# A change to a kernel

A Trainium2 kernel in Tile. Each change is traced through the code before it is run; then its result is given, and at the end why.

## The inputs

The reference program's inputs, by name, type and shape:

~~~text
x: float32 [4, 512, 512]
ctx_1024: float32 [4, 512, 256]
L0_attn_Wqkv_w: float32 [4096, 512]
L0_attn_Wqkv_b: float32 [4096]
L0_attn_lambda_q1: float32 [128]
L0_attn_lambda_k1: float32 [128]
L0_attn_lambda_q2: float32 [128]
L0_attn_lambda_k2: float32 [128]
L0_attn_subln_w: float32 [256]
L0_attn_out_w: float32 [512, 2048]
L0_attn_out_b: float32 [512]
L0_xattn_in_proj_w: float32 [512, 256]
L0_xattn_conv_w: float32 [512, 1, 4]
L0_xattn_conv_b: float32 [512]
L0_xattn_x_proj_w: float32 [48, 512]
L0_xattn_dt_proj_w: float32 [512, 16]
L0_xattn_dt_proj_b: float32 [512]
L0_xattn_A_log: float32 [512, 16]
L0_xattn_D: float32 [512]
L0_ffn_sw1: float32 [256, 512]
L0_ffn_swg: float32 [256, 512]
L0_ffn_sw2: float32 [512, 256]
L0_ffn_rw1: float32 [16, 256, 128]
L0_ffn_rwg: float32 [16, 256, 128]
L0_ffn_rw2: float32 [16, 128, 256]
L0_ffn_Wg: float32 [16, 512]
L0_ffn_Wdown: float32 [128, 512]
L0_ffn_Wup: float32 [512, 128]
L0_ffn_biases: float32 [16]
~~~

## The kernel

This version passes the check below.

~~~python
import math
from contextlib import ExitStack
import concourse.bass as bass
import concourse.tile as tile
from concourse import mybir
from concourse.masks import make_causal_mask, make_identity
from concourse._compat import with_exitstack
F32 = mybir.dt.float32
AF = mybir.ActivationFunctionType
ALU = mybir.AluOpType
AX = mybir.AxisListType
PSUM = bass.MemoryType.PSUM
DRAM = bass.MemoryType.DRAM
P = 128
B, S, HID = 4, 512, 512
NT = S // P
NH, NG, HD = 8, 4, 128
LAMBDA_INIT = 0.8 - 0.6 * math.exp(-0.3 * 1)
EPS = 1e-5
CTX, DI, NST, DTR, KC = 256, 512, 16, 16, 4
ND = DI // P
LAT, FH, NE, SCALE = 128, 256, 16, 2.5
NEG = -1e30
AHEAD = 1200
PER_UNIT, PER_EXPERT = 54 / 160, 19 / 37
def hurried(tc, steps, ahead):
    while True:
        with tc.high_priority(offset=ahead):
            try:
                next(steps)
            except StopIteration:
                return
        yield
def beside(main, side, per_main):
    owed = 0.0
    for _ in main:
        owed += per_main
        while owed >= 1:
            next(side, None)
            owed -= 1
@with_exitstack
def decoder_kernel(
    ctx: ExitStack,
    tc: tile.TileContext,
    x, xT, ctxT,
    wqkvT, bqkv, bv, lam4, subln, owT, ob,
    inT, convw, convb, xpT, dtT, dtb, alog, dskip,
    sw1T, swgT, sw2T, rw1T, rwgT, rw2T, wgT, wdT, wuT, gbias,
    out,
):
    nc = tc.nc
    const = ctx.enter_context(tc.tile_pool(name="const", bufs=1))
    small = ctx.enter_context(tc.tile_pool(name="small", bufs=4))
    dram = ctx.enter_context(tc.tile_pool(name="scratch", bufs=1, space=DRAM))
    sp = ctx.enter_context(tc.tile_pool(name="scan", bufs=1))
    wk_ = ctx.enter_context(tc.tile_pool(name="work", bufs=2))
    wp = ctx.enter_context(tc.tile_pool(name="weights", bufs=1))
    ps_s = ctx.enter_context(tc.tile_pool(name="ps_s", bufs=3, space=PSUM))
    ps_t = ctx.enter_context(tc.tile_pool(name="ps_t", bufs=1, space=PSUM))
    ps_o = ctx.enter_context(tc.tile_pool(name="ps_o", bufs=1, space=PSUM))
    ps_m = ctx.enter_context(tc.tile_pool(name="ps_m", bufs=2, space=PSUM))
    ps_x = ctx.enter_context(tc.tile_pool(name="ps_x", bufs=1, space=PSUM))
    def load(pool, shape, src, tag, name=None, bufs=None):
        t = pool.tile(shape, F32, tag=tag, name=name or tag, bufs=bufs)
        nc.sync.dma_start(out=t, in_=src)
        return t
    ident = const.tile([P, P], F32, tag="ident", name="ident")
    make_identity(nc, ident)
    mhalf = const.tile([P, NT], F32, tag="mhalf", name="mhalf")
    nc.gpsimd.memset(mhalf, -0.5)
    one = const.tile([P, 1], F32, tag="one", name="one")
    nc.gpsimd.memset(one, 1.0)
    res = [const.tile([P, NT, HID], F32, tag=f"res{b}", name=f"res{b}") for b in range(B)]
    bc_d = [dram.tile([2, NST, S], F32, tag=f"bc{b}", name=f"bc_d{b}") for b in range(B)]
    y_d = [dram.tile([P, ND, S], F32, tag=f"y{b}", name=f"y_d{b}") for b in range(B)]
    w_dr = [dram.tile([NE, S], F32, tag=f"w{b}", name=f"w_dr{b}") for b in range(B)]
    das = [const.tile([P, 2, S], F32, tag=f"da{k}", name=f"da{k}") for k in range(3)]
    for t in das:
        nc.gpsimd.memset(t[:, 1, 0:1], 0.0)
    def layernorm(src, dst):
        st = small.tile([P, NT, 6], F32, tag="ln_st", name="ln_st")
        mv = small.tile([P, NT, 2], F32, tag="ln_mv", name="ln_mv")
        ve = small.tile([P, NT], F32, tag="ln_ve", name="ln_ve")
        rs = small.tile([P, NT], F32, tag="ln_rs", name="ln_rs")
        nb = small.tile([P, NT], F32, tag="ln_nb", name="ln_nb")
        for i in range(NT):
            nc.vector.bn_stats(out=st[:, i, :], in_=src[:, i, :])
            nc.vector.bn_aggr(out=mv[:, i, :], in_=st[:, i, :])
        nc.vector.tensor_scalar(ve, mv[:, :, 1], EPS, None, ALU.add)
        nc.gpsimd.tensor_tensor(rs, ve, mhalf, ALU.pow)
        nc.vector.scalar_tensor_tensor(nb, mv[:, :, 0], -1.0, rs, ALU.mult, ALU.mult)
        for i in range(NT):
            nc.scalar.activation(
                dst[:, i, :], src[:, i, :], AF.Identity, bias=nb[:, i : i + 1], scale=rs[:, i : i + 1]
            )
    def load_qkv(g):
        q = slice(g * 512, (g + 1) * 512)
        k = slice(2048 + g * 256, 2048 + (g + 1) * 256)
        v = slice(3072 + g * 256, 3072 + (g + 1) * 256)
        wk = load(wp, [P, 4, 256], wqkvT[:, k].rearrange("(c p) n -> p c n", p=P), "wk")
        wv = load(wp, [P, 4, 256], wqkvT[:, v].rearrange("(c p) n -> p c n", p=P), "wv")
        wq = load(wp, [P, 4, 512], wqkvT[:, q].rearrange("(c p) n -> p c n", p=P), "wq")
        return wq, wk, wv
    def load_ow(g):
        return load(wp, [P, 4, HID], owT[g * 512 : (g + 1) * 512, :].rearrange("(c p) n -> p c n", p=P), "ow")
    def load_xT(b):
        return load(wk_, [P, 4, S], xT[b].rearrange("(c p) t -> p c t", p=P), "t8", "xT", bufs=1)
    xT0 = load_xT(0)
    w0 = load_qkv(0)
    bq = load(const, [P, 32], bqkv, "bq")
    w_in = load(const, [P, 2, DI], inT.rearrange("(c p) n -> p c n", p=P), "w_in")
    cw = load(const, [P, ND, KC], convw, "cw")
    cb = load(const, [P, ND], convb, "cb")
    cT0 = load(sp, [P, 2, S], ctxT[0].rearrange("(c p) t -> p c t", p=P), "pair", "cT", bufs=2)
    bvb = load(const, [P, NG * 256], bv.partition_broadcast(P), "bvb")
    w_xp = load(const, [P, ND, 48], xpT.rearrange("(c p) n -> p c n", p=P), "w_xp")
    w_dt = load(const, [DTR, DI], dtT, "w_dt")
    db = load(const, [P, ND], dtb, "db")
    dsk = load(const, [P, ND], dskip, "dsk")
    a_neg = load(const, [P, ND, NST], alog, "a_neg")
    nc.scalar.activation(a_neg, a_neg, AF.Exp)
    nc.vector.tensor_scalar(a_neg, a_neg, -1.0, None, ALU.mult)
    sub = load(const, [P, 2], subln, "sub")
    nc.vector.tensor_scalar(sub, sub, 1.0 - LAMBDA_INIT, None, ALU.mult)
    lt = load(sp, [P, 4 * HD], lam4.partition_broadcast(P), "xm", "lt", bufs=2)
    lt = lt.rearrange("p (a c d) -> p a c d", a=2, c=2)
    lp = sp.tile([P, 2, HD], F32, tag="xm", name="lp", bufs=2)
    ls = const.tile([P, 2], F32, tag="ls", name="ls")
    nlam = const.tile([P, 1], F32, tag="nlam", name="nlam")
    nc.vector.tensor_tensor(lp, lt[:, :, 0, :], lt[:, :, 1, :], ALU.mult)
    nc.vector.tensor_reduce(ls, lp, AX.X, ALU.add)
    nc.scalar.activation(ls, ls, AF.Exp)
    nc.vector.tensor_tensor(nlam, ls[:, 1:2], ls[:, 0:1], ALU.subtract)
    nc.vector.tensor_scalar(nlam, nlam, -LAMBDA_INIT, None, ALU.add)
    mask = const.tile([P, S], F32, tag="mask", name="mask")
    nc.gpsimd.memset(mask[:, : S - P], 0.0)
    make_causal_mask(nc, mask[:, S - P :], NEG)
    obb = load(wk_, [P, HID], ob.partition_broadcast(P), "pT", "obb")
    for b in range(B):
        nc.sync.dma_start(out=res[b], in_=x[b].rearrange("(i p) d -> p i d", p=P))
        nc.gpsimd.tensor_tensor(res[b], res[b], obb.unsqueeze(1).to_broadcast([P, NT, HID]), ALU.add)
    qk_scale = HD ** -0.5
    def project_T(dst, w, n, xTb, col):
        ps = ps_m.tile([P, S], F32, tag="mm", name="ps_qk")
        for c in range(4):
            nc.tensor.matmul(
                ps, lhsT=w[:, c, n * P : (n + 1) * P], rhs=xTb[:, c, :], start=(c == 0), stop=(c == 3)
            )
        nc.scalar.activation(dst, ps, AF.Identity, bias=bq[:, col : col + 1])
    def attention():
        for g in range(NG):
            wq, wk, wv = w0 if g == 0 else load_qkv(g)
            ow = load_ow(g)
            for b in range(B):
                xTb = xT0 if g == 0 and b == 0 else load_xT(b)
                kT = wk_.tile([P, 2, S], F32, tag="kT", name="kT")
                for c in range(2):
                    project_T(kT[:, c, :], wk, c, xTb, 16 + g * 2 + c)
                v = wk_.tile([P, NT, 256], F32, tag="v", name="v")
                for i in range(NT):
                    ps = ps_m.tile([P, S], F32, tag="mm", name="ps_v")
                    for c in range(4):
                        nc.tensor.matmul(
                            ps[:, :256], lhsT=xTb[:, c, i * P : (i + 1) * P], rhs=wv[:, c, :],
                            start=(c == 0), stop=(c == 3),
                        )
                    nc.vector.tensor_tensor(
                        v[:, i, :], ps[:, :256], bvb[:, g * 256 : (g + 1) * 256], ALU.add
                    )
                yield
                qTs = []
                for hh in range(2):
                    qT = wk_.tile([P, 2, S], F32, tag="qT", name="qT")
                    for c in range(2):
                        project_T(qT[:, c, :], wq, hh * 2 + c, xTb, (g * 2 + hh) * 2 + c)
                    qTs.append(qT)
                oTs = []
                for hh in range(2):
                    qT = qTs[hh]
                    o = wk_.tile([P, NT, 256], F32, tag="o", name="o")
                    ms = small.tile([P, NT], F32, tag="ms", name="ms")
                    for i in range(NT):
                        w = (i + 1) * P
                        nm = small.tile([P, 2], F32, tag="nm", name="nm")
                        sm = small.tile([P, 2], F32, tag="sm", name="sm")
                        e = wk_.tile([P, 2, S], F32, tag="e", name="e")
                        for c in range(2):
                            s = ps_s.tile([P, S], F32, tag="s", name="s")
                            nc.tensor.matmul(
                                s[:, :w], lhsT=qT[:, c, i * P : w], rhs=kT[:, c, :w], start=True, stop=True
                            )
                            nc.vector.tensor_tensor_reduce(
                                out=e[:, c, :w], in0=s[:, :w], in1=mask[:, S - w :], scale=-qk_scale, scalar=3e38,
                                op0=ALU.add, op1=ALU.min, accum_out=nm[:, c : c + 1],
                            )
                            nc.scalar.activation(
                                e[:, c, :w], e[:, c, :w], AF.Exp, bias=nm[:, c : c + 1], scale=-1.0,
                                accum_out=sm[:, c : c + 1],
                            )
                        rl = small.tile([P, 2], F32, tag="rl", name="rl")
                        cf = small.tile([P, 1], F32, tag="cf", name="cf")
                        nc.vector.reciprocal(rl, sm)
                        nc.vector.scalar_tensor_tensor(
                            cf, sm[:, 0:1], nlam, rl[:, 1:2], ALU.mult, ALU.mult
                        )
                        nc.vector.scalar_tensor_tensor(
                            e[:, 0, :w], e[:, 1, :w], cf, e[:, 0, :w], ALU.mult, ALU.add
                        )
                        pt = ps_t.tile([P, S], F32, tag="tr", name="pt")
                        for j in range(i + 1):
                            nc.tensor.transpose(
                                pt[:, j * P : (j + 1) * P], e[:, 0, j * P : (j + 1) * P], ident
                            )
                        pT = wk_.tile([P, S], F32, tag="pT", name="pT")
                        nc.scalar.copy(pT[:, :w], pt[:, :w])
                        po = ps_o.tile([P, 256], F32, tag="po", name="po")
                        for j in range(i + 1):
                            nc.tensor.matmul(
                                po, lhsT=pT[:, j * P : (j + 1) * P], rhs=v[:, j, :],
                                start=(j == 0), stop=(j == i),
                            )
                        nc.scalar.activation(o[:, i, :], po, AF.Copy, scale=rl[:, 0:1])
                        sq = wk_.tile([P, 256], F32, tag="sq", name="sq", bufs=1)
                        nc.scalar.activation(sq, o[:, i, :], AF.Square, accum_out=ms[:, i : i + 1])
                        yield
                    rs = small.tile([P, NT], F32, tag="rs", name="rs")
                    nc.vector.tensor_scalar(ms, ms, 1.0 / 256, EPS, ALU.mult, ALU.add)
                    nc.gpsimd.tensor_tensor(rs, ms, mhalf, ALU.pow)
                    for i in range(NT):
                        nc.scalar.activation(o[:, i, :], o[:, i, :], AF.Copy, scale=rs[:, i : i + 1])
                    oT = wk_.tile([P, 2, S], F32, tag="oT", name="oT")
                    for c in range(2):
                        pt = ps_t.tile([P, S], F32, tag="tr", name="pt_o")
                        for i in range(NT):
                            nc.tensor.transpose(
                                pt[:, i * P : (i + 1) * P], o[:, i, c * P : (c + 1) * P], ident
                            )
                        nc.scalar.activation(oT[:, c, :], pt, AF.Copy, scale=sub[:, c : c + 1])
                    oTs.append(oT)
                for i in range(NT):
                    ps = ps_m.tile([P, HID], F32, tag="mm", name="ps_out")
                    for c in range(4):
                        nc.tensor.matmul(
                            ps, lhsT=oTs[c // 2][:, c % 2, i * P : (i + 1) * P], rhs=ow[:, c, :],
                            start=(c == 0), stop=(c == 3),
                        )
                    nc.vector.tensor_tensor(res[b][:, i, :], res[b][:, i, :], ps, ALU.add)
                if g == NG - 1:
                    layernorm(res[b], res[b])
                yield
    def scan():
        turn = 0
        for b in range(B):
            cT = cT0 if b == 0 else load(
                sp, [P, 2, S], ctxT[b].rearrange("(c p) t -> p c t", p=P), "pair", "cT", bufs=2
            )
            y = sp.tile([P, ND, S], F32, tag="y", name="y")
            dt = sp.tile([P, ND, S], F32, tag="dt", name="dt")
            du = sp.tile([P, ND, S], F32, tag="du", name="du")
            for d in range(ND):
                ps = ps_x.tile([P, S], F32, tag="x", name="ps_in")
                for c in range(2):
                    nc.tensor.matmul(
                        ps, lhsT=w_in[:, c, d * P : (d + 1) * P], rhs=cT[:, c, :], start=(c == 0), stop=(c == 1)
                    )
                xm = sp.tile([P, S + KC - 1], F32, tag="xm", name="xm", bufs=2)
                nc.gpsimd.memset(xm[:, : KC - 1], 0.0)
                nc.scalar.copy(xm[:, KC - 1 :], ps)
                cv = dt[:, d, :]
                nc.vector.tensor_scalar(
                    cv, xm[:, :S], cw[:, d, 0:1], cb[:, d : d + 1], ALU.mult, ALU.add
                )
                for k in range(1, KC):
                    nc.vector.scalar_tensor_tensor(
                        cv, xm[:, k : k + S], cw[:, d, k : k + 1], cv, ALU.mult, ALU.add
                    )
            yield
            nc.scalar.activation(du, dt, AF.Sigmoid)
            nc.gpsimd.tensor_tensor(y, dt, du, ALU.mult)
            ps = ps_x.tile([P, S], F32, tag="x", name="ps_x")
            for d in range(ND):
                nc.tensor.matmul(
                    ps[:48, :], lhsT=w_xp[:, d, :], rhs=y[:, d, :], start=(d == 0), stop=(d == ND - 1)
                )
            xd = sp.tile([48, S], F32, tag="xd", name="xd")
            nc.scalar.copy(xd, ps[:48, :])
            nc.sync.dma_start(out=bc_d[b].rearrange("t n l -> (t n) l"), in_=xd[DTR:48, :])
            yield
            low = []
            for d in range(ND):
                ps = ps_x.tile([P, S], F32, tag="x", name="ps_dt")
                nc.tensor.matmul(
                    ps, lhsT=w_dt[:, d * P : (d + 1) * P], rhs=xd[:DTR, :], start=True, stop=True
                )
                t = du[:, d, :]
                nc.scalar.activation(t, ps, AF.Abs, bias=db[:, d : d + 1])
                nc.vector.tensor_scalar(dt[:, d, :], ps, db[:, d : d + 1], 0.0, ALU.add, ALU.max)
                nc.scalar.activation(t, t, AF.Exp, scale=-1.0)
                if d % 2 == 0:
                    low.append(sp.tile([P, 2, S], F32, tag="h", name="lo", bufs=3))
                lo = low[-1][:, d % 2, :]
                nc.vector.tensor_scalar(lo, t, 1.0, -1.0, ALU.add, ALU.add)
                nc.vector.tensor_tensor(lo, t, lo, ALU.subtract)
            nc.scalar.activation(du, du, AF.Ln, bias=one)
            for d in range(ND):
                nc.gpsimd.tensor_tensor(du[:, d, :], du[:, d, :], low[d // 2][:, d % 2, :], ALU.add)
                nc.gpsimd.tensor_tensor(dt[:, d, :], dt[:, d, :], du[:, d, :], ALU.add)
                nc.gpsimd.tensor_tensor(du[:, d, :], dt[:, d, :], y[:, d, :], ALU.mult)
                nc.vector.tensor_scalar(y[:, d, :], y[:, d, :], dsk[:, d : d + 1], None, ALU.mult)
            for n in range(NST):
                bc = sp.tile([P, 2, S], F32, tag="pair", name="bc", bufs=2)
                nc.sync.dma_start(out=bc, in_=bc_d[b][:, n, :].partition_broadcast(P))
                for d in range(0, ND, 2):
                    h = sp.tile([P, 2, S], F32, tag="h", name="h", bufs=3)
                    nc.vector.tensor_tensor(
                        h, du[:, d : d + 2, :], bc[:, 0:1, :].to_broadcast([P, 2, S]), ALU.mult
                    )
                    da = das[turn % 3]
                    turn += 1
                    nc.scalar.activation(da[:, 0, :], dt[:, d, :], AF.Exp, scale=a_neg[:, d, n : n + 1])
                    nc.scalar.activation(
                        da[:, 1, 1:], dt[:, d + 1, 1:], AF.Exp, scale=a_neg[:, d + 1, n : n + 1]
                    )
                    hf = h.rearrange("p a t -> p (a t)")
                    nc.vector.tensor_tensor_scan(
                        hf, da.rearrange("p a t -> p (a t)"), hf, 0.0, ALU.mult, ALU.add
                    )
                    nc.vector.tensor_tensor(h, h, bc[:, 1:2, :].to_broadcast([P, 2, S]), ALU.mult)
                    nc.vector.tensor_tensor(y[:, d : d + 2, :], y[:, d : d + 2, :], h, ALU.add)
                yield
            nc.sync.dma_start(out=y_d[b], in_=y)
    def glu(pg, ph, dst):
        r = wk_.tile([P, S], F32, tag="e", name="relu")
        nc.scalar.activation(r, pg, AF.Relu)
        nc.scalar.activation(r, r, AF.Square)
        nc.vector.tensor_tensor(dst, r, ph, ALU.mult)
    def prologue(b):
        yb = load(wk_, [P, ND, S], y_d[b], "t8", "yb", bufs=1)
        for i in range(NT):
            sg = wk_.tile([P, HID], F32, tag="pT", name="sg")
            nc.scalar.activation(sg, res[b][:, i, :], AF.Sigmoid)
            nc.gpsimd.tensor_tensor(sg, sg, res[b][:, i, :], ALU.mult)
            nc.vector.tensor_tensor(yb[:, i, :], yb[:, i, :], sg, ALU.mult)
        for i in range(NT):
            pt = ps_t.tile([P, HID], F32, tag="tr", name="pt_y")
            for d in range(ND):
                nc.tensor.transpose(pt[:, d * P : (d + 1) * P], yb[:, d, i * P : (i + 1) * P], ident)
            nc.vector.tensor_tensor(res[b][:, i, :], res[b][:, i, :], pt, ALU.add)
        layernorm(res[b], res[b])
        x2T = wk_.tile([P, 4, S], F32, tag="t8", name="x2T", bufs=1)
        for c in range(4):
            pt = ps_t.tile([P, S], F32, tag="tr", name="pt_x")
            for i in range(NT):
                nc.tensor.transpose(pt[:, i * P : (i + 1) * P], res[b][:, i, c * P : (c + 1) * P], ident)
            nc.scalar.copy(x2T[:, c, :], pt)
        pl = ps_m.tile([P, S], F32, tag="mm", name="ps_gate")
        for i in range(NT):
            for c in range(4):
                nc.tensor.matmul(
                    pl[:, i * NE : (i + 1) * NE], lhsT=x2T[:, c, i * P : (i + 1) * P], rhs=w_g[:, c, :],
                    start=(c == 0), stop=(c == 3),
                )
        pr = small.tile([P, NT, NE], F32, tag="pr", name="pr")
        nc.scalar.activation(pr.rearrange("p i e -> p (i e)"), pl[:, : NT * NE], AF.Sigmoid)
        sc = small.tile([P, NT, NE], F32, tag="sc", name="sc")
        nc.vector.tensor_tensor(sc, pr, gb.unsqueeze(1).to_broadcast([P, NT, NE]), ALU.add)
        m8 = small.tile([P, NT, 8], F32, tag="m8", name="m8")
        rp = small.tile([P, NT, NE], F32, tag="rp", name="rp")
        for i in range(NT):
            nc.vector.max(out=m8[:, i, :], in_=sc[:, i, :])
            nc.vector.match_replace(
                out=rp[:, i, :], in_to_replace=m8[:, i, :], in_values=sc[:, i, :], imm_value=-3e38
            )
        nc.vector.tensor_tensor(rp, rp, sc, ALU.not_equal)
        nc.vector.tensor_tensor(pr, pr, rp, ALU.mult)
        sp_ = small.tile([P, NT], F32, tag="sp", name="sp")
        nc.vector.tensor_reduce(sp_, pr, AX.X, ALU.add)
        nc.vector.reciprocal(sp_, sp_)
        nc.vector.scalar_tensor_tensor(
            pr, pr, SCALE, sp_.unsqueeze(2).to_broadcast([P, NT, NE]), ALU.mult, ALU.mult
        )
        pt = ps_t.tile([P, S], F32, tag="tr", name="pt_w")
        for i in range(NT):
            nc.tensor.transpose(pt[:NE, i * P : (i + 1) * P], pr[:, i, :], ident)
        wT = wk_.tile([NE, S], F32, tag="sq", name="wT", bufs=1)
        nc.scalar.copy(wT, pt[:NE, :])
        nc.sync.dma_start(out=w_dr[b], in_=wT)
        ps = ps_m.tile([P, S], F32, tag="mm", name="ps_lat")
        for c in range(4):
            nc.tensor.matmul(ps, lhsT=w_d[:, c, :], rhs=x2T[:, c, :], start=(c == 0), stop=(c == 3))
        xl = wk_.tile([P, S], F32, tag="kT", name="xl")
        nc.scalar.copy(xl, ps)
        sh = wk_.tile([P, 2, S], F32, tag="v", name="sh")
        for k in range(2):
            pg = ps_s.tile([P, S], F32, tag="s", name="pg_s")
            for c in range(4):
                nc.tensor.matmul(
                    pg, lhsT=w_sg[:, c, k * P : (k + 1) * P], rhs=x2T[:, c, :], start=(c == 0), stop=(c == 3)
                )
            ph = ps_s.tile([P, S], F32, tag="s", name="ph_s")
            for c in range(4):
                nc.tensor.matmul(
                    ph, lhsT=w_s1[:, c, k * P : (k + 1) * P], rhs=x2T[:, c, :], start=(c == 0), stop=(c == 3)
                )
            glu(pg, ph, sh[:, k, :])
        return xl, sh
    sc_steps = scan()
    beside(hurried(tc, attention(), AHEAD), sc_steps, PER_UNIT)
    w_g = load(wp, [P, 4, NE], wgT.rearrange("(c p) n -> p c n", p=P), "w_g")
    gb = load(wp, [P, NE], gbias.partition_broadcast(P), "gb")
    w_d = load(wp, [P, 4, LAT], wdT.rearrange("(c p) n -> p c n", p=P), "w_d")
    w_sg = load(wp, [P, 4, FH], swgT.rearrange("(c p) n -> p c n", p=P), "wk", "w_sg")
    w_s1 = load(wp, [P, 4, FH], sw1T.rearrange("(c p) n -> p c n", p=P), "wv", "w_s1")
    w_s2 = load(wp, [P, 2, HID], sw2T.rearrange("(c p) n -> p c n", p=P), "wq", "w_s2")
    w_u = load(wp, [P, HID], wuT, "ow", "w_u")
    def feed():
        ahead = prologue(0)
        yield
        for b in range(B):
            xl, sh = ahead
            pa = ps_o.tile([P, S], F32, tag="po", name="pa")
            for e in range(NE):
                if e == NE // 4 and b + 1 < B:
                    ahead = prologue(b + 1)
                w_e = wp.tile([P, 3, FH], F32, tag="w_e", name="w_e", bufs=2)
                nc.sync.dma_start(out=w_e[:, 0, :], in_=rwgT[:, e, :])
                nc.sync.dma_start(out=w_e[:, 1, :], in_=rw1T[:, e, :])
                nc.sync.dma_start(out=w_e[:, 2, :].rearrange("p (k n) -> p k n", k=2), in_=rw2T[:, e, :, :])
                wb = wk_.tile([P, S], F32, tag="qT", name="wb")
                nc.sync.dma_start(out=wb, in_=w_dr[b][e, :].partition_broadcast(P))
                xw = wk_.tile([P, S], F32, tag="oT", name="xw")
                nc.gpsimd.tensor_tensor(xw, xl, wb, ALU.mult)
                for k in range(2):
                    pg = ps_s.tile([P, S], F32, tag="s", name="pg")
                    nc.tensor.matmul(pg, lhsT=w_e[:, 0, k * P : (k + 1) * P], rhs=xl, start=True, stop=True)
                    ph = ps_s.tile([P, S], F32, tag="s", name="ph")
                    nc.tensor.matmul(ph, lhsT=w_e[:, 1, k * P : (k + 1) * P], rhs=xw, start=True, stop=True)
                    ht = wk_.tile([P, S], F32, tag="o", name="ht")
                    glu(pg, ph, ht)
                    nc.tensor.matmul(
                        pa, lhsT=w_e[:, 2, k * LAT : (k + 1) * LAT], rhs=ht,
                        start=(e == 0 and k == 0), stop=(e == NE - 1 and k == 1),
                    )
                yield
            aT = wk_.tile([P, S], F32, tag="pT", name="aT")
            nc.scalar.copy(aT, pa)
            for i in range(NT):
                po = ps_m.tile([P, HID], F32, tag="mm", name="ps_y")
                for k in range(2):
                    nc.tensor.matmul(
                        po, lhsT=sh[:, k, i * P : (i + 1) * P], rhs=w_s2[:, k, :], start=(k == 0), stop=False
                    )
                nc.tensor.matmul(po, lhsT=aT[:, i * P : (i + 1) * P], rhs=w_u, start=False, stop=True)
                nc.vector.tensor_tensor(res[b][:, i, :], res[b][:, i, :], po, ALU.add)
            layernorm(res[b], res[b])
            nc.sync.dma_start(out=out[b].rearrange("(i p) d -> p i d", p=P), in_=res[b])
            yield
    beside(hurried(tc, feed(), AHEAD), sc_steps, PER_EXPERT)
def _layout(i):
    import numpy as np
    def cols(a, *shape):
        a = np.asarray(a).reshape(-1, P, *shape)
        return np.swapaxes(a, 0, 1)
    d = {
        "x": i["x"],
        "xT": np.swapaxes(i["x"], 1, 2),
        "ctxT": np.swapaxes(i["ctx_1024"], 1, 2),
        "wqkvT": i["L0_attn_Wqkv_w"].T,
        "bqkv": cols(i["L0_attn_Wqkv_b"]),
        "bv": i["L0_attn_Wqkv_b"][3072:],
        "lam4": np.concatenate([i[f"L0_attn_lambda_{n}"] for n in ("q1", "k1", "q2", "k2")]),
        "subln": cols(i["L0_attn_subln_w"]),
        "owT": i["L0_attn_out_w"].T,
        "ob": i["L0_attn_out_b"],
        "inT": i["L0_xattn_in_proj_w"].T,
        "convw": cols(i["L0_xattn_conv_w"], KC),
        "convb": cols(i["L0_xattn_conv_b"]),
        "xpT": i["L0_xattn_x_proj_w"].T,
        "dtT": i["L0_xattn_dt_proj_w"].T,
        "dtb": cols(i["L0_xattn_dt_proj_b"]),
        "alog": cols(i["L0_xattn_A_log"], NST),
        "dskip": cols(i["L0_xattn_D"]),
        "sw1T": i["L0_ffn_sw1"].T,
        "swgT": i["L0_ffn_swg"].T,
        "sw2T": i["L0_ffn_sw2"].T,
        "rw1T": i["L0_ffn_rw1"].transpose(2, 0, 1),
        "rwgT": i["L0_ffn_rwg"].transpose(2, 0, 1),
        "rw2T": i["L0_ffn_rw2"].reshape(NE, LAT, 2, P).transpose(3, 0, 2, 1),
        "wgT": i["L0_ffn_Wg"].T,
        "wdT": i["L0_ffn_Wdown"].T,
        "wuT": i["L0_ffn_Wup"].T,
        "gbias": i["L0_ffn_biases"],
    }
    return {k: np.ascontiguousarray(v) for k, v in d.items()}
def kernel(**inputs):
    import numpy as _np
    import concourse.bacc as _bacc
    from concourse.bass_utils import run_bass_kernel_spmd as _run
    nc = _bacc.Bacc("TRN2", target_bir_lowering=False, num_devices=1)
    arrays, args = {}, []
    for name, a in _layout({k: _np.asarray(v) for k, v in inputs.items()}).items():
        arrays[f"in_{name}_dram"] = a
        args.append(
            nc.dram_tensor(f"in_{name}_dram", a.shape, mybir.dt.from_np(a.dtype), kind="ExternalInput").ap()
        )
    args.append(nc.dram_tensor("out_0_dram", (B, S, HID), F32, kind="ExternalOutput").ap())
    with tile.TileContext(nc) as tc:
        decoder_kernel(tc, *args)
    r = _run(nc, [arrays], core_ids=[0])
    return r.results[0]["out_0_dram"]
~~~

## The check

Each version is built for the chip and then run in the instruction-level simulator with its race detector on. The run must end, and the outputs must be finite and agree with the reference within bounds. A version can fail by a data race, a semaphore race, a deadlock, NaN or inf, wrong values, a read of memory that it has not written, or a refusal by the build. The simulator fills memory that was never written with NaN and refuses most reads of bytes that still belong to an earlier tile. Tile gives a tile its slot at its first write; tiles of one tag take their slots in the order in which the code first writes them, while other ready work may be reordered; a deadlock over slots is found when the kernel is built.

## Change 1, to the kernel above

~~~diff
--- before.py
+++ after.py
@@ -21,20 +21,21 @@
 ND = DI // P
 LAT, FH, NE, SCALE = 128, 256, 16, 2.5
 NEG = -1e30
-AHEAD = 1200
-PER_UNIT, PER_EXPERT = 54 / 160, 19 / 37
+AHEAD = 600
+STEPS = 1 + 8 * (NG * B - 1) + 2
+SHARE = (54 / STEPS, 19 / 38)
 def hurried(tc, steps, ahead):
     while True:
         with tc.high_priority(offset=ahead):
             try:
-                next(steps)
+                k = next(steps)
             except StopIteration:
                 return
-        yield
-def beside(main, side, per_main):
+        yield k
+def beside(main, side, share):
     owed = 0.0
-    for _ in main:
-        owed += per_main
+    for k in main:
+        owed += share[k]
         while owed >= 1:
             next(side, None)
             owed -= 1
@@ -56,10 +57,9 @@
     wk_ = ctx.enter_context(tc.tile_pool(name="work", bufs=2))
     wp = ctx.enter_context(tc.tile_pool(name="weights", bufs=1))
     ps_s = ctx.enter_context(tc.tile_pool(name="ps_s", bufs=3, space=PSUM))
-    ps_t = ctx.enter_context(tc.tile_pool(name="ps_t", bufs=1, space=PSUM))
+    ps_t = ctx.enter_context(tc.tile_pool(name="ps_t", bufs=2, space=PSUM))
     ps_o = ctx.enter_context(tc.tile_pool(name="ps_o", bufs=1, space=PSUM))
     ps_m = ctx.enter_context(tc.tile_pool(name="ps_m", bufs=2, space=PSUM))
-    ps_x = ctx.enter_context(tc.tile_pool(name="ps_x", bufs=1, space=PSUM))
     def load(pool, shape, src, tag, name=None, bufs=None):
         t = pool.tile(shape, F32, tag=tag, name=name or tag, bufs=bufs)
         nc.sync.dma_start(out=t, in_=src)
@@ -74,7 +74,7 @@
     bc_d = [dram.tile([2, NST, S], F32, tag=f"bc{b}", name=f"bc_d{b}") for b in range(B)]
     y_d = [dram.tile([P, ND, S], F32, tag=f"y{b}", name=f"y_d{b}") for b in range(B)]
     w_dr = [dram.tile([NE, S], F32, tag=f"w{b}", name=f"w_dr{b}") for b in range(B)]
-    das = [const.tile([P, 2, S], F32, tag=f"da{k}", name=f"da{k}") for k in range(3)]
+    das = [const.tile([P, 2, S], F32, tag=f"da{k}", name=f"da{k}") for k in range(2)]
     for t in das:
         nc.gpsimd.memset(t[:, 1, 0:1], 0.0)
     def layernorm(src, dst):
@@ -93,26 +93,28 @@
             nc.scalar.activation(
                 dst[:, i, :], src[:, i, :], AF.Identity, bias=nb[:, i : i + 1], scale=rs[:, i : i + 1]
             )
-    def load_qkv(g):
-        q = slice(g * 512, (g + 1) * 512)
+    def load_kv(g):
         k = slice(2048 + g * 256, 2048 + (g + 1) * 256)
         v = slice(3072 + g * 256, 3072 + (g + 1) * 256)
         wk = load(wp, [P, 4, 256], wqkvT[:, k].rearrange("(c p) n -> p c n", p=P), "wk")
         wv = load(wp, [P, 4, 256], wqkvT[:, v].rearrange("(c p) n -> p c n", p=P), "wv")
-        wq = load(wp, [P, 4, 512], wqkvT[:, q].rearrange("(c p) n -> p c n", p=P), "wq")
-        return wq, wk, wv
+        bvb = load(wp, [P, 256], bv[g * 256 : (g + 1) * 256].partition_broadcast(P), "bvb")
+        return wk, wv, bvb
+    def load_q(g):
+        q = slice(g * 512, (g + 1) * 512)
+        return load(wp, [P, 4, 512], wqkvT[:, q].rearrange("(c p) n -> p c n", p=P), "wq")
     def load_ow(g):
         return load(wp, [P, 4, HID], owT[g * 512 : (g + 1) * 512, :].rearrange("(c p) n -> p c n", p=P), "ow")
     def load_xT(b):
         return load(wk_, [P, 4, S], xT[b].rearrange("(c p) t -> p c t", p=P), "t8", "xT", bufs=1)
     xT0 = load_xT(0)
-    w0 = load_qkv(0)
+    kv0 = load_kv(0)
+    wq0 = load_q(0)
     bq = load(const, [P, 32], bqkv, "bq")
     w_in = load(const, [P, 2, DI], inT.rearrange("(c p) n -> p c n", p=P), "w_in")
     cw = load(const, [P, ND, KC], convw, "cw")
     cb = load(const, [P, ND], convb, "cb")
     cT0 = load(sp, [P, 2, S], ctxT[0].rearrange("(c p) t -> p c t", p=P), "pair", "cT", bufs=2)
-    bvb = load(const, [P, NG * 256], bv.partition_broadcast(P), "bvb")
     w_xp = load(const, [P, ND, 48], xpT.rearrange("(c p) n -> p c n", p=P), "w_xp")
     w_dt = load(const, [DTR, DI], dtT, "w_dt")
     db = load(const, [P, ND], dtb, "db")
@@ -140,6 +142,7 @@
         nc.sync.dma_start(out=res[b], in_=x[b].rearrange("(i p) d -> p i d", p=P))
         nc.gpsimd.tensor_tensor(res[b], res[b], obb.unsqueeze(1).to_broadcast([P, NT, HID]), ALU.add)
     qk_scale = HD ** -0.5
+    po2 = ps_o.tile([P, 2, 256], F32, tag="po", name="po")
     def project_T(dst, w, n, xTb, col):
         ps = ps_m.tile([P, S], F32, tag="mm", name="ps_qk")
         for c in range(4):
@@ -147,106 +150,161 @@
                 ps, lhsT=w[:, c, n * P : (n + 1) * P], rhs=xTb[:, c, :], start=(c == 0), stop=(c == 3)
             )
         nc.scalar.activation(dst, ps, AF.Identity, bias=bq[:, col : col + 1])
+    class Unit:
+        def __init__(self, u):
+            self.g, self.b = u // B, u % B
+    def project_k(u, c):
+        if c == 0:
+            u.kT = wk_.tile([P, 2, S], F32, tag="kT", name="kT")
+        project_T(u.kT[:, c, :], u.wk, c, u.xT, 16 + u.g * 2 + c)
+    def project_v(u, half):
+        if half == 0:
+            u.v = wk_.tile([P, NT, 256], F32, tag="v", name="v")
+        for i in (2 * half, 2 * half + 1):
+            ps = ps_m.tile([P, S], F32, tag="mm", name="ps_v")
+            for c in range(4):
+                nc.tensor.matmul(
+                    ps[:, :256], lhsT=u.xT[:, c, i * P : (i + 1) * P], rhs=u.wv[:, c, :],
+                    start=(c == 0), stop=(c == 3),
+                )
+            nc.vector.tensor_tensor(u.v[:, i, :], ps[:, :256], u.bvb, ALU.add)
+    def project_q(u, hh, c):
+        if c == 0:
+            u.qT[hh] = wk_.tile([P, 2, S], F32, tag="qT", name="qT")
+        project_T(u.qT[hh][:, c, :], u.wq, hh * 2 + c, u.xT, (u.g * 2 + hh) * 2 + c)
+    def softmax(u, hh, i):
+        w = (i + 1) * P
+        if i == 0:
+            u.l1[hh] = small.tile([P, NT], F32, tag="l1", name="l1")
+        nm = small.tile([P, 2], F32, tag="nm", name="nm")
+        l2 = small.tile([P, 1], F32, tag="l2", name="l2")
+        e = wk_.tile([P, 2, S], F32, tag="e", name="e", bufs=3)
+        sums = (u.l1[hh][:, i : i + 1], l2)
+        for c in range(2):
+            s = ps_s.tile([P, S], F32, tag="s", name="s")
+            nc.tensor.matmul(
+                s[:, :w], lhsT=u.qT[hh][:, c, i * P : w], rhs=u.kT[:, c, :w], start=True, stop=True
+            )
+            nc.vector.tensor_tensor_reduce(
+                out=e[:, c, :w], in0=s[:, :w], in1=mask[:, S - w :], scale=-qk_scale, scalar=3e38,
+                op0=ALU.add, op1=ALU.min, accum_out=nm[:, c : c + 1],
+            )
+            nc.scalar.activation(
+                e[:, c, :w], e[:, c, :w], AF.Exp, bias=nm[:, c : c + 1], scale=-1.0, accum_out=sums[c]
+            )
+        cf = small.tile([P, 1], F32, tag="cf", name="cf")
+        nc.vector.reciprocal(l2, l2)
+        nc.vector.scalar_tensor_tensor(cf, sums[0], nlam, l2, ALU.mult, ALU.mult)
+        nc.vector.scalar_tensor_tensor(e[:, 0, :w], e[:, 1, :w], cf, e[:, 0, :w], ALU.mult, ALU.add)
+        return u, hh, i, e
+    def values(u, hh, i, e):
+        w = (i + 1) * P
+        if i == 0:
+            u.o[hh] = wk_.tile([P, NT, 256], F32, tag="o", name="o")
+            u.ms[hh] = small.tile([P, NT], F32, tag="ms", name="ms")
+        pt = ps_t.tile([P, S], F32, tag="tr", name="pt")
+        for j in range(i + 1):
+            nc.tensor.transpose(pt[:, j * P : (j + 1) * P], e[:, 0, j * P : (j + 1) * P], ident)
+        pT = wk_.tile([P, S], F32, tag="pT", name="pT")
+        nc.scalar.copy(pT[:, :w], pt[:, :w])
+        po = po2[:, i % 2, :]
+        for j in range(i + 1):
+            nc.tensor.matmul(
+                po, lhsT=pT[:, j * P : (j + 1) * P], rhs=u.v[:, j, :], start=(j == 0), stop=(j == i)
+            )
+        nc.scalar.copy(u.o[hh][:, i, :], po)
+        sq = wk_.tile([P, 256], F32, tag="sq", name="sq", bufs=1)
+        nc.scalar.activation(sq, po, AF.Square, accum_out=u.ms[hh][:, i : i + 1])
+        if i == NT - 1:
+            l1, ms = u.l1[hh], u.ms[hh]
+            rs = small.tile([P, NT], F32, tag="rs", name="rs")
+            nc.vector.scalar_tensor_tensor(rs, l1, EPS, l1, ALU.mult, ALU.mult)
+            nc.vector.scalar_tensor_tensor(ms, ms, 1.0 / 256, rs, ALU.mult, ALU.add)
+            nc.gpsimd.tensor_tensor(rs, ms, mhalf, ALU.pow)
+            for k in range(NT):
+                nc.scalar.activation(u.o[hh][:, k, :], u.o[hh][:, k, :], AF.Copy, scale=rs[:, k : k + 1])
+    def turn_o(u, hh):
+        oT = wk_.tile([P, 2, S], F32, tag="oT", name="oT")
+        for c in range(2):
+            pt = ps_t.tile([P, S], F32, tag="tr", name="pt_o")
+            for i in range(NT):
+                nc.tensor.transpose(
+                    pt[:, i * P : (i + 1) * P], u.o[hh][:, i, c * P : (c + 1) * P], ident
+                )
+            nc.scalar.activation(oT[:, c, :], pt, AF.Copy, scale=sub[:, c : c + 1])
+        u.oT[hh] = oT
+    def project_out(u, i):
+        ps = ps_m.tile([P, HID], F32, tag="mm", name="ps_out")
+        for c in range(4):
+            nc.tensor.matmul(
+                ps, lhsT=u.oT[c // 2][:, c % 2, i * P : (i + 1) * P], rhs=u.ow[:, c, :],
+                start=(c == 0), stop=(c == 3),
+            )
+        nc.vector.tensor_tensor(res[u.b][:, i, :], res[u.b][:, i, :], ps, ALU.add)
+        if i == NT - 1 and u.g == NG - 1:
+            layernorm(res[u.b], res[u.b])
     def attention():
-        for g in range(NG):
-            wq, wk, wv = w0 if g == 0 else load_qkv(g)
-            ow = load_ow(g)
-            for b in range(B):
-                xTb = xT0 if g == 0 and b == 0 else load_xT(b)
-                kT = wk_.tile([P, 2, S], F32, tag="kT", name="kT")
-                for c in range(2):
-                    project_T(kT[:, c, :], wk, c, xTb, 16 + g * 2 + c)
-                v = wk_.tile([P, NT, 256], F32, tag="v", name="v")
-                for i in range(NT):
-                    ps = ps_m.tile([P, S], F32, tag="mm", name="ps_v")
-                    for c in range(4):
-                        nc.tensor.matmul(
-                            ps[:, :256], lhsT=xTb[:, c, i * P : (i + 1) * P], rhs=wv[:, c, :],
-                            start=(c == 0), stop=(c == 3),
-                        )
-                    nc.vector.tensor_tensor(
-                        v[:, i, :], ps[:, :256], bvb[:, g * 256 : (g + 1) * 256], ALU.add
-                    )
-                yield
-                qTs = []
-                for hh in range(2):
-                    qT = wk_.tile([P, 2, S], F32, tag="qT", name="qT")
-                    for c in range(2):
-                        project_T(qT[:, c, :], wq, hh * 2 + c, xTb, (g * 2 + hh) * 2 + c)
-                    qTs.append(qT)
-                oTs = []
-                for hh in range(2):
-                    qT = qTs[hh]
-                    o = wk_.tile([P, NT, 256], F32, tag="o", name="o")
-                    ms = small.tile([P, NT], F32, tag="ms", name="ms")
-                    for i in range(NT):
-                        w = (i + 1) * P
-                        nm = small.tile([P, 2], F32, tag="nm", name="nm")
-                        sm = small.tile([P, 2], F32, tag="sm", name="sm")
-                        e = wk_.tile([P, 2, S], F32, tag="e", name="e")
-                        for c in range(2):
-                            s = ps_s.tile([P, S], F32, tag="s", name="s")
-                            nc.tensor.matmul(
-                                s[:, :w], lhsT=qT[:, c, i * P : w], rhs=kT[:, c, :w], start=True, stop=True
-                            )
-                            nc.vector.tensor_tensor_reduce(
-                                out=e[:, c, :w], in0=s[:, :w], in1=mask[:, S - w :], scale=-qk_scale, scalar=3e38,
-                                op0=ALU.add, op1=ALU.min, accum_out=nm[:, c : c + 1],
-                            )
-                            nc.scalar.activation(
-                                e[:, c, :w], e[:, c, :w], AF.Exp, bias=nm[:, c : c + 1], scale=-1.0,
-                                accum_out=sm[:, c : c + 1],
-                            )
-                        rl = small.tile([P, 2], F32, tag="rl", name="rl")
-                        cf = small.tile([P, 1], F32, tag="cf", name="cf")
-                        nc.vector.reciprocal(rl, sm)
-                        nc.vector.scalar_tensor_tensor(
-                            cf, sm[:, 0:1], nlam, rl[:, 1:2], ALU.mult, ALU.mult
-                        )
-                        nc.vector.scalar_tensor_tensor(
-                            e[:, 0, :w], e[:, 1, :w], cf, e[:, 0, :w], ALU.mult, ALU.add
-                        )
-                        pt = ps_t.tile([P, S], F32, tag="tr", name="pt")
-                        for j in range(i + 1):
-                            nc.tensor.transpose(
-                                pt[:, j * P : (j + 1) * P], e[:, 0, j * P : (j + 1) * P], ident
-                            )
-                        pT = wk_.tile([P, S], F32, tag="pT", name="pT")
-                        nc.scalar.copy(pT[:, :w], pt[:, :w])
-                        po = ps_o.tile([P, 256], F32, tag="po", name="po")
-                        for j in range(i + 1):
-                            nc.tensor.matmul(
-                                po, lhsT=pT[:, j * P : (j + 1) * P], rhs=v[:, j, :],
-                                start=(j == 0), stop=(j == i),
-                            )
-                        nc.scalar.activation(o[:, i, :], po, AF.Copy, scale=rl[:, 0:1])
-                        sq = wk_.tile([P, 256], F32, tag="sq", name="sq", bufs=1)
-                        nc.scalar.activation(sq, o[:, i, :], AF.Square, accum_out=ms[:, i : i + 1])
-                        yield
-                    rs = small.tile([P, NT], F32, tag="rs", name="rs")
-                    nc.vector.tensor_scalar(ms, ms, 1.0 / 256, EPS, ALU.mult, ALU.add)
-                    nc.gpsimd.tensor_tensor(rs, ms, mhalf, ALU.pow)
-                    for i in range(NT):
-                        nc.scalar.activation(o[:, i, :], o[:, i, :], AF.Copy, scale=rs[:, i : i + 1])
-                    oT = wk_.tile([P, 2, S], F32, tag="oT", name="oT")
-                    for c in range(2):
-                        pt = ps_t.tile([P, S], F32, tag="tr", name="pt_o")
-                        for i in range(NT):
-                            nc.tensor.transpose(
-                                pt[:, i * P : (i + 1) * P], o[:, i, c * P : (c + 1) * P], ident
-                            )
-                        nc.scalar.activation(oT[:, c, :], pt, AF.Copy, scale=sub[:, c : c + 1])
-                    oTs.append(oT)
-                for i in range(NT):
-                    ps = ps_m.tile([P, HID], F32, tag="mm", name="ps_out")
-                    for c in range(4):
-                        nc.tensor.matmul(
-                            ps, lhsT=oTs[c // 2][:, c % 2, i * P : (i + 1) * P], rhs=ow[:, c, :],
-                            start=(c == 0), stop=(c == 3),
-                        )
-                    nc.vector.tensor_tensor(res[b][:, i, :], res[b][:, i, :], ps, ALU.add)
-                if g == NG - 1:
-                    layernorm(res[b], res[b])
+        NU = NG * B
+        def begin(n):
+            u = Unit(n)
+            u.qT, u.o, u.ms, u.l1, u.oT = {}, {}, {}, {}, {}
+            u.xT = xT0 if n == 0 else load_xT(u.b)
+            if u.b == 0:
+                u.wk, u.wv, u.bvb = kv0 if n == 0 else load_kv(u.g)
+            else:
+                p = units[n - 1]
+                u.wk, u.wv, u.bvb = p.wk, p.wv, p.bvb
+            return u
+        def weights_q(n):
+            u = units[n]
+            u.wq = (wq0 if n == 0 else load_q(u.g)) if u.b == 0 else units[n - 1].wq
+        units = {0: begin(0)}
+        u = units[0]
+        project_k(u, 0)
+        project_k(u, 1)
+        weights_q(0)
+        project_q(u, 0, 0)
+        project_q(u, 0, 1)
+        project_v(u, 0)
+        project_v(u, 1)
+        yield
+        waiting = []
+        for n in range(NU + 1):
+            u = units.get(n)
+            p = units.get(n - 1)
+            q = None
+            for t in range(8):
+                hh, i = divmod(t, NT)
+                if u is not None:
+                    waiting.append(softmax(u, hh, i))
+                    if t == 0:
+                        project_q(u, 1, 0)
+                        project_q(u, 1, 1)
+                    if n + 1 < NU:
+                        if t == 1:
+                            q = units[n + 1] = begin(n + 1)
+                        elif t in (2, 3):
+                            project_k(q, t - 2)
+                        elif t in (4, 5):
+                            project_v(q, t - 4)
+                        elif t in (6, 7):
+                            if t == 6:
+                                weights_q(n + 1)
+                            project_q(q, 0, t - 6)
+                while waiting and (len(waiting) > 2 or u is None):
+                    values(*waiting.pop(0))
+                    if u is None:
+                        break
+                if t == 3 and p is not None:
+                    turn_o(p, 1)
+                    p.ow = load_ow(p.g) if p.b == 0 else units[n - 2].ow
+                if t in (4, 5, 6) and p is not None:
+                    for i in {4: (0,), 5: (1,), 6: (2, 3)}[t]:
+                        project_out(p, i)
+                if t == 7 and u is not None:
+                    turn_o(u, 0)
+                if u is None and t > 6:
+                    break
                 yield
     def scan():
         turn = 0
@@ -258,7 +316,7 @@
             dt = sp.tile([P, ND, S], F32, tag="dt", name="dt")
             du = sp.tile([P, ND, S], F32, tag="du", name="du")
             for d in range(ND):
-                ps = ps_x.tile([P, S], F32, tag="x", name="ps_in")
+                ps = ps_m.tile([P, S], F32, tag="mm", name="ps_in")
                 for c in range(2):
                     nc.tensor.matmul(
                         ps, lhsT=w_in[:, c, d * P : (d + 1) * P], rhs=cT[:, c, :], start=(c == 0), stop=(c == 1)
@@ -277,7 +335,7 @@
             yield
             nc.scalar.activation(du, dt, AF.Sigmoid)
             nc.gpsimd.tensor_tensor(y, dt, du, ALU.mult)
-            ps = ps_x.tile([P, S], F32, tag="x", name="ps_x")
+            ps = ps_m.tile([P, S], F32, tag="mm", name="ps_x")
             for d in range(ND):
                 nc.tensor.matmul(
                     ps[:48, :], lhsT=w_xp[:, d, :], rhs=y[:, d, :], start=(d == 0), stop=(d == ND - 1)
@@ -288,7 +346,7 @@
             yield
             low = []
             for d in range(ND):
-                ps = ps_x.tile([P, S], F32, tag="x", name="ps_dt")
+                ps = ps_m.tile([P, S], F32, tag="mm", name="ps_dt")
                 nc.tensor.matmul(
                     ps, lhsT=w_dt[:, d * P : (d + 1) * P], rhs=xd[:DTR, :], start=True, stop=True
                 )
@@ -315,7 +373,7 @@
                     nc.vector.tensor_tensor(
                         h, du[:, d : d + 2, :], bc[:, 0:1, :].to_broadcast([P, 2, S]), ALU.mult
                     )
-                    da = das[turn % 3]
+                    da = das[turn % 2]
                     turn += 1
                     nc.scalar.activation(da[:, 0, :], dt[:, d, :], AF.Exp, scale=a_neg[:, d, n : n + 1])
                     nc.scalar.activation(
@@ -329,12 +387,12 @@
                     nc.vector.tensor_tensor(y[:, d : d + 2, :], y[:, d : d + 2, :], h, ALU.add)
                 yield
             nc.sync.dma_start(out=y_d[b], in_=y)
-    def glu(pg, ph, dst):
-        r = wk_.tile([P, S], F32, tag="e", name="relu")
+    def glu(pg, ph, dst, tag="e", bufs=3):
+        r = wk_.tile([P, S], F32, tag=tag, name="relu", bufs=bufs)
         nc.scalar.activation(r, pg, AF.Relu)
         nc.scalar.activation(r, r, AF.Square)
         nc.vector.tensor_tensor(dst, r, ph, ALU.mult)
-    def prologue(b):
+    def prologue(b, w_sg, w_s1):
         yb = load(wk_, [P, ND, S], y_d[b], "t8", "yb", bufs=1)
         for i in range(NT):
             sg = wk_.tile([P, HID], F32, tag="pT", name="sg")
@@ -382,7 +440,7 @@
         pt = ps_t.tile([P, S], F32, tag="tr", name="pt_w")
         for i in range(NT):
             nc.tensor.transpose(pt[:NE, i * P : (i + 1) * P], pr[:, i, :], ident)
-        wT = wk_.tile([NE, S], F32, tag="sq", name="wT", bufs=1)
+        wT = wk_.tile([NE, S], F32, tag="pT", name="wT")
         nc.scalar.copy(wT, pt[:NE, :])
         nc.sync.dma_start(out=w_dr[b], in_=wT)
         ps = ps_m.tile([P, S], F32, tag="mm", name="ps_lat")
@@ -402,27 +460,29 @@
                 nc.tensor.matmul(
                     ph, lhsT=w_s1[:, c, k * P : (k + 1) * P], rhs=x2T[:, c, :], start=(c == 0), stop=(c == 3)
                 )
-            glu(pg, ph, sh[:, k, :])
+            glu(pg, ph, sh[:, k, :], "pT", 2)
         return xl, sh
-    sc_steps = scan()
-    beside(hurried(tc, attention(), AHEAD), sc_steps, PER_UNIT)
     w_g = load(wp, [P, 4, NE], wgT.rearrange("(c p) n -> p c n", p=P), "w_g")
     gb = load(wp, [P, NE], gbias.partition_broadcast(P), "gb")
     w_d = load(wp, [P, 4, LAT], wdT.rearrange("(c p) n -> p c n", p=P), "w_d")
-    w_sg = load(wp, [P, 4, FH], swgT.rearrange("(c p) n -> p c n", p=P), "wk", "w_sg")
-    w_s1 = load(wp, [P, 4, FH], sw1T.rearrange("(c p) n -> p c n", p=P), "wv", "w_s1")
-    w_s2 = load(wp, [P, 2, HID], sw2T.rearrange("(c p) n -> p c n", p=P), "wq", "w_s2")
-    w_u = load(wp, [P, HID], wuT, "ow", "w_u")
+    def shared_weights():
+        w_sg = load(wp, [P, 4, FH], swgT.rearrange("(c p) n -> p c n", p=P), "wk", "w_sg")
+        w_s1 = load(wp, [P, 4, FH], sw1T.rearrange("(c p) n -> p c n", p=P), "wv", "w_s1")
+        w_s2 = wp.tile([P, 3, HID], F32, tag="wq", name="w_s2")
+        nc.sync.dma_start(out=w_s2[:, :2, :], in_=sw2T.rearrange("(c p) n -> p c n", p=P))
+        nc.sync.dma_start(out=w_s2[:, 2, :], in_=wuT)
+        return w_sg, w_s1, w_s2
     def feed():
-        ahead = prologue(0)
-        yield
+        w_sg, w_s1, w_s2 = shared_weights()
+        ahead = prologue(0, w_sg, w_s1)
+        yield 1
         for b in range(B):
             xl, sh = ahead
-            pa = ps_o.tile([P, S], F32, tag="po", name="pa")
+            pa = ps_t.tile([P, S], F32, tag="tr", name="pa")
             for e in range(NE):
                 if e == NE // 4 and b + 1 < B:
-                    ahead = prologue(b + 1)
-                w_e = wp.tile([P, 3, FH], F32, tag="w_e", name="w_e", bufs=2)
+                    ahead = prologue(b + 1, w_sg, w_s1)
+                w_e = wp.tile([P, 3, FH], F32, tag="w_e", name="w_e", bufs=3)
                 nc.sync.dma_start(out=w_e[:, 0, :], in_=rwgT[:, e, :])
                 nc.sync.dma_start(out=w_e[:, 1, :], in_=rw1T[:, e, :])
                 nc.sync.dma_start(out=w_e[:, 2, :].rearrange("p (k n) -> p k n", k=2), in_=rw2T[:, e, :, :])
@@ -441,7 +501,7 @@
                         pa, lhsT=w_e[:, 2, k * LAT : (k + 1) * LAT], rhs=ht,
                         start=(e == 0 and k == 0), stop=(e == NE - 1 and k == 1),
                     )
-                yield
+                yield 1
             aT = wk_.tile([P, S], F32, tag="pT", name="aT")
             nc.scalar.copy(aT, pa)
             for i in range(NT):
@@ -450,12 +510,22 @@
                     nc.tensor.matmul(
                         po, lhsT=sh[:, k, i * P : (i + 1) * P], rhs=w_s2[:, k, :], start=(k == 0), stop=False
                     )
-                nc.tensor.matmul(po, lhsT=aT[:, i * P : (i + 1) * P], rhs=w_u, start=False, stop=True)
+                nc.tensor.matmul(po, lhsT=aT[:, i * P : (i + 1) * P], rhs=w_s2[:, 2, :], start=False, stop=True)
                 nc.vector.tensor_tensor(res[b][:, i, :], res[b][:, i, :], po, ALU.add)
             layernorm(res[b], res[b])
             nc.sync.dma_start(out=out[b].rearrange("(i p) d -> p i d", p=P), in_=res[b])
-            yield
-    beside(hurried(tc, feed(), AHEAD), sc_steps, PER_EXPERT)
+            yield 1
+    def work():
+        att, ffn = attention(), feed()
+        for _ in range(STEPS):
+            next(att)
+            yield 0
+        next(ffn)
+        yield 1
+        for _ in att:
+            yield 0
+        yield from ffn
+    beside(hurried(tc, work(), AHEAD), scan(), SHARE)
 def _layout(i):
     import numpy as np
     def cols(a, *shape):
~~~

### Trace

1. The hunks, in the diff's order.
 - `AHEAD` becomes 600. `STEPS` = 1 + 8·15 + 2 = 123. `beside` takes a share per yielded key.
 - PSUM: `ps_t` goes to 2 buffers and `ps_x` is dropped.
 - `das` goes from 3 to 2. `bvb` becomes a per-group tile in `wp`.
 - `load_qkv` is split into `load_kv` and `load_q`.
 - `po2` is one PSUM tile for the whole kernel.
 - Attention becomes staged functions over 16 units with a `waiting` list; `e` has 3 buffers, and `l1`/`l2` replace `sm`/`rl`.
 - The scan's PSUM tiles move to `mm`; `da` uses `turn % 2`.
 - `glu` takes a tag, `wT` moves to `pT`, `pa` to `tr`, `w_u` into `w_s2[:, 2, :]`, and `w_e` to 3 buffers.
 - `work()` inserts the first feed step before attention ends.

2. Space. PSUM is 3 + 2 + 1 + 2 = 8 banks; `po2` is 2·256·4 = 2048 bytes, one bank. SBUF per partition before: const about 59,300, small about 5,400, scan about 51,300, work 63,488, weights 33,088, together about 212,500. The Trainium skill's SBUF page gives about 208 KiB usable (212,992), so the delta matters: `das` −4096, const `bvb` −4096, `wp` `bvb` +1024, `e` +4096, `sq` −1024 (it no longer holds the 2048-byte `wT`), `w_e` +3072. The net is −1024. In `small`, `sm` and `rl` (8 bytes each) leave, `l2` (4) and `l1` (16) arrive: +4 bytes over each of 4 buffers, or nothing after padding. The total falls.

3. Does `values` read an `e` whose slot another softmax has taken? At n=0, t=0 and 1 append without a pop. At t=2 the third `e` is written, then `waiting.pop(0)` consumes t=0. Three live tiles meet three buffers. At n=1, t=0 pops unit 0's t=6; t=1 pops its t=7. At n=16 `u is None`, so one pop happens at t=0 and one at t=1. All 128 tiles are consumed.

4. Projection tiles through a middle unit n.
 - `xT` (1 buffer): `begin(n+1)` runs at t=1, after the last reader, `project_q(u, 1, 1)` at t=0.
 - `kT`: the next is written at t=2, over unit n−1's.
 - `v`: the next is written at t=4; unit n−1's last reader was popped at t=1.
 - `qT`: `q.qT[0]` at t=6 follows `qT[0]`'s last reader at t=3. `qT[1]` at n+1, t=0 follows `qT[1]`'s reader at n, t=7.
 No slot is wanted before its readers are written.

5. Output tiles. `o[0]` of n is first written at t=2 while `o[1]` of n−1 lives until `turn_o(p, 1)` at t=3: two live, two buffers. `o[1]` of n begins at t=6, `turn_o(u, 0)` is at t=7, after `values(u,0,3)` popped at t=5. `oT[0]` arrives at t=7 and `oT[1]` at the next t=3; both are read through t=6, before the next `oT[0]`. For `ow`, p.b == 0 loads at t=3; the older weights were last read at t=6 of the previous n. Otherwise `units[n - 2].ow` was set one round earlier. These counts fit.

6. Weights. `wk`, `wv`, `bvb` of a new group load at t=1, their old readers having ended at t=5 of the previous n. `wq` loads at t=6, after `project_q(u, 1, 1)` at t=0. The slice of `bv` covers the columns that the old `bvb` slice covered.

7. Arithmetic. Formerly o was divided by l1 and scaled by (mean(o²)+EPS)^−½. Now o is unnormalised, `rs` = EPS·l1², `ms` = sum/256 + `rs`, and o·ms^−½ equals the former value. `cf` = l1·nlam/l2 is unchanged. Are all four `l1` columns written when read? `values` at i=3 follows four softmax calls, each writing column i by `accum_out`. Yes. The GpSimd pow touches SBUF only.

8. `po2` shares a bank between even and odd i. Could a `start` in half 1 destroy half 0? The PSUM page says `first_mm` clears bits and not data, but that it would spoil an open group. Group i's matmuls depend on one `pT` copy and on `v`, written a round earlier, and are issued before group i+1's. Half 0 is closed by then and its data stays for `nc.scalar.copy` and the Square. Could TensorE write one half while ScalarE reads the other? The halves belong to one tensor, and Tile serialises same-bank pairs of two engines within a tensor, so no collision remains. `po2` is fully written in each half before each read.

9. The feed's first step inserted. 1 + 8·15 steps end n=14; two more cover n=15, t=0 and t=1. `wk`/`wv` were last read at n=14, t=5, and `wq` at n=15, t=0, so `shared_weights` has free slots. `res[0]` received unit 12 and its layernorm at n=13, t=6. `xl` needs a `kT` slot: unit 14's is free, unit 15's stays live. `sh` needs a `v` slot: unit 14's `v` was last read by the pop at n=15, t=1, just before. Two `e` tiles are waiting; the prologue's `glu` uses `pT`, so none is needed from `e`. `t8` is free after t=0. Nothing here waits on later attention.

10. The tail of attention yields n=15 t=2..7 and n=16 t=0..6: 13 steps. Unit 15's `turn_o(p, 1)` at n=16, t=3 follows both pops, and `project_out` ends at t=6. At t=7 the loop breaks with nothing outstanding.

11. Is `y_d[b]` written before its prologue reads it? The scan has 18 yields per batch, with the store at the next call: calls 19, 37, 55, 73. The first 123 steps give 53 or 54 calls, past 19. The attention tail adds 13·54/123 = 5.7, and feed yields 0.5 each. `prologue(1)` is at about 54+5.7+2.5 = 62, past 37. `prologue(2)`: 22 yields, about 70, past 55. `prologue(3)`: 39 yields, about 79, past 73. All stores precede their loads.

12. `pa` in `tr` holds one slot through 16 experts while the next prologue writes nine `tr` tiles. Slots come from a free pool, so those tiles reuse the other bank, each evacuated before the next one. The scan's `mm` tiles are evacuated by the scan's own earlier work and wait on no later attention tile; two banks suffice.

13. Remaining details. `da[:, 1, 0:1]` stays zero, as the second Exp writes from column 1. `w_s2` is three rows of 512 in a 4·512 slot, and its third row is written by its own DMA before use. `wT` is tracked through `w_dr`. Three `w_e` buffers only loosen reuse.

14. Forecast: no fault was followed to a failure. The riskiest new access is ScalarE reading `po2[:, i % 2, :]` beside TensorE writing the other half; the single `po2 = ps_o.tile(...)`, which keeps both under one tensor's bank tracking, closes it. The version is expected to pass.

Verdict before the run: it passes the check (chance of passing: 82 in 100).

### Result

The version passed the check.

## Why change 1 passed

A near version deadlocked:

~~~text
DeadlockException: Deadlock detected!
Tile w_e_7021 (needed by I-7022, InstDMACopy from kernel.py::486) is waiting for a slot of tag 'w_e' (without tag= or offset=, a tile's tag is its name) of pool 'weights' (bufs=3); all of that tag's slots are held by w_e_6776, w_e_6842, w_e_6950.
Tile wb_6780 (needed by I-6781, InstDMACopy from kernel.py::490) is waiting for a slot of tag 'qT' of pool 'work' (bufs=2); all of that tag's slots are held by qT_6372, qT_6497.
Tile ps_x_7051 (needed by I-7052, InstMatmult from kernel.py::340) is waiting for a slot of tag 'mm' of pool 'ps_m' (bufs=2); all of that tag's slots are held by ps_out_6944, ps_out_7015.
[cut]
~~~

From that version to this one:

~~~diff
--- before.py
+++ after.py
@@ -388,6 +388,6 @@
                 yield
             nc.sync.dma_start(out=y_d[b], in_=y)
-    def glu(pg, ph, dst):
-        r = wk_.tile([P, S], F32, tag="e", name="relu", bufs=3)
+    def glu(pg, ph, dst, tag="e", bufs=3):
+        r = wk_.tile([P, S], F32, tag=tag, name="relu", bufs=bufs)
         nc.scalar.activation(r, pg, AF.Relu)
         nc.scalar.activation(r, r, AF.Square)
@@ -461,5 +461,5 @@
                     ph, lhsT=w_s1[:, c, k * P : (k + 1) * P], rhs=x2T[:, c, :], start=(c == 0), stop=(c == 3)
                 )
-            glu(pg, ph, sh[:, k, :])
+            glu(pg, ph, sh[:, k, :], "pT", 2)
         return xl, sh
     w_g = load(wp, [P, 4, NE], wgT.rearrange("(c p) n -> p c n", p=P), "w_g")
@@ -521,7 +521,9 @@
             next(att)
             yield 0
-        for k in ffn:
-            yield k
-            next(att, None)
+        next(ffn)
+        yield 1
+        for _ in att:
+            yield 0
+        yield from ffn
     beside(hurried(tc, work(), AHEAD), scan(), SHARE)
 def _layout(i):
~~~

The weakest place is the seam in `work()`. After 123 steps unit 15 still has six softmax calls ahead (t=2 to 7), while each expert takes tiles from attention's tags: `wb` from `qT`, `xw` from `oT`, `relu` from `e`, `ht` from `o`, `pg`/`ph` from `s`. `for _ in att:` followed by `yield from ffn` writes all of attention's remaining tiles before the first expert's. Of the feed, only `shared_weights()` and `prologue(0)` go ahead of them, and they take nothing from `qT`.

The near version alternated with `for k in ffn: yield k` and `next(att, None)`, so expert 0 was written after t=2 and before t=3. Its `wb_6780` waits for `qT`, held by `qT_6372` and `qT_6497`, likely unit 15's pair. The first of those is read once more at t=3. That softmax writes its scores into `s`, behind expert 0's `ph`, and `ph` needs `xw`, which needs `wb`. Its `e` is also behind expert 0's second `relu`. So the cycle closes. The held `ps_out` tiles likely follow: `turn_o(p, 1)` at t=3 needs an `oT` slot behind `xw`.

The deciding rule is in the check's text: tiles of one tag are first written in code order. The message names the slots and holders. The loop edit alone was not run. The deadlock arises while building, so nothing reaches a chip.

The trace in hindsight. The forecast was right. Steps 9 and 10 decided it: the first feed step finds free slots, and 13 attention steps then finish with nothing outstanding. The gap is that no step compared the experts' `wb`, `xw`, `relu` and `ht` with unit 15's `qT`, `oT`, `e` and `o`, so what `for _ in att:` prevents was never named. The pass settles the doubts over slots in steps 3 to 6, 9 and 12 and over the store order in step 11 for this build.

To carry over. When a new phase is interleaved with an old one that shares its tags, list for each shared tag the old tiles still to be read at the seam, and check that their remaining readers need no slot queued behind tiles of the new phase that wait, themselves or through what they need, for the slots of those old tiles.
